# A change to a kernel

A Trainium2 kernel in raw Bass. Each change is traced through the code before it is run; then its result is given, and at the end why.

## The inputs

From the reference program:

~~~python
kernel_name = 'mk_gnn_ffn_d2_gnn_r32_17fb08'
~~~

The reference program's inputs, by name, type and shape:

~~~text
x: float32 [3125, 256]
src: int32 [50000]
dst: int32 [50000]
edge_type_64: int32 [50000]
L0_gnn_W: float32 [256, 256]
L0_gnn_a_src: float32 [8, 32]
L0_gnn_a_dst: float32 [8, 32]
L0_gnn_bias: float32 [256]
L0_ffn_Wr: float32 [256, 8]
L0_ffn_br: float32 [8]
L0_ffn_W1: float32 [8, 256, 512]
L0_ffn_b1: float32 [8, 512]
L0_ffn_W2: float32 [8, 512, 256]
L0_ffn_b2: float32 [8, 256]
L0_ffn_gamma: float32 [256]
L0_ffn_beta: float32 [256]
L1_gnn_query_emb: float32 [256]
L1_gnn_Wq: float32 [256, 256]
L1_gnn_bq: float32 [256]
L1_gnn_Wk: float32 [256, 256]
L1_gnn_bk: float32 [256]
L1_gnn_Wv: float32 [256, 256]
L1_gnn_bv: float32 [256]
L1_gnn_rel_w: float32 [64, 64]
L1_gnn_Wo: float32 [256, 256]
L1_gnn_bo: float32 [256]
L1_gnn_gamma: float32 [256]
L1_gnn_beta: float32 [256]
L1_ffn_router_w: float32 [32, 256]
L1_ffn_router_b: float32 [32]
L1_ffn_W1: float32 [32, 256, 64]
L1_ffn_b1: float32 [32, 64]
L1_ffn_W2: float32 [32, 64, 256]
L1_ffn_b2: float32 [32, 256]
~~~

## The kernel

This version passes the check below. Parts that the changes do not touch are left out, as marked.

~~~python
from contextlib import ExitStack
import numpy as np
import concourse.bass as bass
from concourse import mybir
F32 = mybir.dt.float32
BF16 = mybir.dt.bfloat16
I32 = mybir.dt.int32
U32 = mybir.dt.uint32
ALU = mybir.AluOpType
ACT = mybir.ActivationFunctionType
AX_X = mybir.AxisListType.X
P = 128
N = 3125
E = 50000
D = 256
DC = D // P
WIN = -(-N // P)
# ... lines 18 to 23 left out
BATCH = 16
STEPS = -(-(TILES + WIN - 1) // (2 * BATCH)) * 2 * BATCH
# ... lines 26 to 28 left out
BANK = 512
UNR = 5
# ... lines 31 to 37 left out
H1, F1 = 4, 64
# ... lines 39 to 45 stand in the diff
    def enter(self, i, per, trips, first=0):
        self.entered, self.per, self.trips = self.count, per, trips
        self.at = None if isinstance(i, int) else self.count + (i * per if not first else i * per - first * per)
# ... lines 49 to 54 left out
    def inc(self, ins):
        ins.then_inc(self.sem, 1)
        self.count += 1
    def wait(self):
        self.eng.wait_ge(self.sem, self.value())
    def link(self, ins):
        self.inc(ins)
        self.wait()
# ... lines 63 to 66 left out
def wait(eng, sem, value):
    if not isinstance(value, int) or value > 0:
        eng.wait_ge(sem, value)
class Kernel:
    chain = None
    loads = 0
    def expect_loads(self, n):
        self.loads += n
        return 16 * self.loads
# ... lines 76 to 78 left out
def allocate(ctx, nc, k):
    def dram(name, shape, dt):
        return nc.dram_tensor(name, shape, dt).ap()
    def sb(name, shape, dt=F32):
        return ctx.enter_context(nc.sbuf_tensor(name, shape, dt))
    k.dve_steps = ctx.enter_context(nc.semaphore("dve_steps"))
    k.ln_var = ctx.enter_context(nc.semaphore("ln_var"))
# ... lines 86 to 97 stand in the diff
    k.x_rows = dram("x_rows", [NPAD, D], F32)
# ... lines 99 to 102 left out
    k.iota_col = sb("iota_col", [P, 1])
    k.ones = sb("ones", [P, P])
# ... lines 105 to 120 left out
    def __init__(self, ctx, nc, k, name, turn=0, turns=1):
# ... lines 122 to 126 left out
        self.before, self.turns = k.ln_rounds + turn + 1, turns
# ... lines 128 to 151 left out
        def sb(name, shape, dt=F32):
            return ctx.enter_context(nc.sbuf_tensor(name, shape, dt))
        def ps(name, shape):
            return ctx.enter_context(nc.psum_tensor(name, shape, F32))
        def sem(name):
            return ctx.enter_context(nc.semaphore(name))
        tiles = sb("tiles", [TP, TC, 3, P], I32)
        ends_i = sb("ends_i", [TP, 2, TC], I32)
        ends_w = sb("ends_w", [TP, 2, TC])
        count = sb("count", [TP, TC])
# ... lines 162 to 212 left out
        turned = sem("turned0")
        xt_ready = sem("xt0_ready")
# ... lines 215 to 401 left out
            def turn(w):
                act.wait_ge(turned, w + 1)
                wait(act, mm_done, w + 1 - UNR)
                act.copy(xt[:, w % UNR, :, :], ps_t[w % 2]).then_inc(xt_ready, 1)
            def take(w):
                act.wait_ge(mm_done, w + 1)
                wait(act, h_kept[w // UNR % 2], 32 * (w // XN))
                act.copy(h[:, w % XN, 0:R0], ps_h[w % 2][:, 0:R0])
                act.copy(ad[:, w, :], ps_h[w % 2][:, R0:RW]).then_inc(h_ready, 1)
# ... lines 411 to 450 left out
            def turn(w):
                pe.wait_ge(normed, w + 1)
                wait(pe, xt_ready, w - 1)
                for c in range(DC):
                    mm = pe.transpose(ps_t[w % 2][:, c, :], xn[:, w % XN, c * P:(c + 1) * P], k.ident[:, :])
                mm.then_inc(turned, 1)
# ... lines 457 to 534 left out
GROUP = 4
GROUPS = BATCH // GROUP
BATCHES = STEPS // BATCH
QP = 2
# ... lines 539 to 544 stand in the diff
    def ps(name, shape):
        return ctx.enter_context(nc.psum_tensor(n + name, shape, F32))
    def sem(name):
        return ctx.enter_context(nc.semaphore(n + name))
    R = 3
    two = range(2)
    ring = range(R)
    g = [sb(f"rows{b}", [P, BATCH, R0]) for b in ring]
# ... lines 553 to 559 stand in the diff
    bwd = sb("bwd", [PH, P])
    diff = sb("diff", [PH, P])
# ... lines 562 to 571 left out
    ini2 = sb("ini2", [PH, 2, BATCH])
# ... lines 573 to 581 stand in the diff
    ps_ctx = ps_t[0:PH, A + 2 * BATCH:A + 4 * BATCH]
    ps_fac = ps_t[:, A + 4 * BATCH:A + 4 * BATCH + H]
    look = ps("look", [P, BANK])[:, 0:3 * PH].rearrange("p (s j h) -> p s j h", j=3, h=H)
    steps_in = [sem(f"steps_in{b}") for b in ring]
    rows_in = [sem(f"rows_in{b}") for b in ring]
    masks_ready = sem("masks_ready")
# ... lines 588 to 606 left out
    LAST_BATCH = BATCHES - 1
    BY_ACT = (3,)
# ... lines 609 to 615 stand in the diff
# ... lines 616 to 625 left out
    def _(sp):
# ... lines 627 to 629 left out
        def load_cut(m):
            steps = k.step_cut[m * BATCH:(m + 1) * BATCH, :]
            sp.dma_start(cut[m % R][:, :],
                         steps.unsqueeze(1).to_broadcast([BATCH, H, P + 4])).then_inc(steps_in[m % R], 16)
        def keep_one_hots(m):
            sp.wait_ge(masks_ready, m + 1)
            sp.dma_start(k.step_to[:, m * BATCH * P:(m + 1) * BATCH * P], to_dst[m % R][:, :]).then_inc(kept[m % 2], 16)
            for q in range(GROUPS):
# ... lines 638 to 648 stand in the diff
                load_cut(m + R)
# ... lines 650 to 655 stand in the diff
            if t >= R * BATCH and t % GROUP == 0:
                pool.wait_ge(summed, t - R * BATCH + GROUP)
# ... lines 658 to 668 left out
    def _(v):
# ... lines 670 to 738 left out
        def values(m, q, half, groups=1):
            if q == half == 0:
                v.wait_ge(prob_in_rows, m + 1)
            lo = q * GROUP + half * GROUP // 2
            steps = slice(lo, lo + GROUP // 2)
            vals = g[m % R][:, steps, 0:D].rearrange("p s (h f) -> p s h f", h=H)
            pr = ps_p.rearrange("p (s h) -> p s h", h=H)[:, steps, :]
            ins = v.tensor_tensor(vals, vals, pr.unsqueeze(3).to_broadcast([P, GROUP // 2, H, F]), ALU.mult)
            if half:
                ins.then_inc(hot_ready, groups)
        def add(m, steps, w):
            for s in steps:
# ... lines 751 to 754 left out
# ... lines 755 to 764 stand in the diff
# ... lines 765 to 821 left out
        values(LAST_BATCH, 0, 1, groups=2)
# ... lines 823 to 827 left out
    def _(act):
        def masks(m):
            if m >= BATCHES:
                return
            act.wait_ge(steps_in[m % R], 32 * (m // R + 1))
            wait_kept(act, m - R)
            act.activation(to_dst[m % R][:, :], rel[m % R][:, :], ACT.Abs, scale=-1.0, bias=k.iota_col[:, 0:1]
                           ).then_inc(distances, 1)
            act.wait_ge(distances, m + 1)
            act.activation(to_dst[m % R][:, :], to_dst[m % R][:, :], ACT.Relu, scale=-1.0, bias=k.ones[:, 0:1]
                           ).then_inc(masks_ready, 1)
        def values(m, steps):
            for s in steps:
                row = g[m % R][:, s, :]
                for h in range(H):
                    x = row[:, h * F:(h + 1) * F]
                    ins = act.activation(x, x, ACT.Copy, scale=row[:, D + h:D + h + 1])
            if steps[-1] == BATCH - 1:
                ins.then_inc(msg_ready, 1)
# ... lines 847 to 849 left out
        def probabilities(m):
            act.wait_ge(diff_ready, m + 1)
            act.activation(prob[0:PH, :], diff[:, :], ACT.Exp).then_inc(prob_ready, 1)
# ... lines 853 to 869 stand in the diff
    def _(pe):
# ... lines 871 to 898 left out
        def sums(m, steps):
            for s in steps:
# ... lines 901 to 907 left out
# ... lines 908 to 914 stand in the diff
        turn_probabilities(0)
        look_up(1, load_windows(1), range(BATCH))
# ... lines 917 to 933 stand in the diff
    H, F = H1, F1
    LOTS2 = STEPS // LONG
    PAIRS2 = LONG // QP
    CHUNK = 8
    CHUNKS = STEPS // CHUNK
    CHUNK_PAIRS = CHUNK // QP
# ... lines 940 to 942 left out
    def sb(name, shape, dt=F32):
        return ctx.enter_context(nc.sbuf_tensor(n + name, shape, dt))
    def ps(name, shape):
        return ctx.enter_context(nc.psum_tensor(n + name, shape, F32))
    def sem(name):
        return ctx.enter_context(nc.semaphore(n + name))
    two = range(2)
# ... lines 950 to 952 left out
    spare = k.x[:, :, :].rearrange("p w d -> p (w d)")[:, 0:SPARE * R1].rearrange("p (s r) -> p s r", r=R1)
# ... lines 954 to 959 left out
    def pair_at(t):
        pair = t // QP
        return pair % ROWS_SEMS, 16 * QP * (pair // ROWS_SEMS + 1)
    def pieces(m):
# ... lines 964 to 971 stand in the diff
# ... lines 972 to 983 left out
    node0 = [sb(f"node0_{b}", [H, P]) for b in two]
    ini2 = sb("ini2", [P, 2, LONG])
# ... lines 986 to 992 stand in the diff
# ... lines 993 to 1007 left out
    with_relation = {}
    contexts_made = {}
    ps_t = ps("turned", [P, BANK])
    A = 2 * P
# ... lines 1012 to 1025 stand in the diff
    transposed = sem("transposed")
# ... lines 1027 to 1034 left out
    summed = sem("summed")
# ... lines 1036 to 1042 stand in the diff
        sets = []
# ... lines 1044 to 1054 left out
    def _(sp):
# ... lines 1056 to 1068 stand in the diff
                sp.dma_start(node0[m % 2][:, :], k.step_of[0, m * LONG, :].partition_broadcast(H)
                             ).then_inc(labels_in[b], 16)
        def load_hots(g):
            wait(sp, summed, (g - GROUPS + 1) * GROUP)
# ... lines 1073 to 1142 left out
    @block.vector
# ... lines 1144 to 1160 stand in the diff
            v.wait_ge(looked, m * PAIRS2 + (q + 1))
            keys = rows_at(m * LONG + q * QP, QP)[:, :, 0:D]
            v.tensor_tensor(keys, keys, ps_q[q % 2][:, :, :], ALU.mult).then_inc(look_used, 1)
# ... lines 1164 to 1228 left out
        def add(t, w):
# ... lines 1230 to 1235 left out
            v.tensor_tensor(acc[:, w[t % 8], :], acc[:, w[t % 8], :], psm[t % NB], ALU.add).then_inc(added, 1)
# ... lines 1237 to 1252 stand in the diff
            for q in range(PAIRS2):
# ... lines 1254 to 1272 left out
                elif q == 2:
# ... lines 1274 to 1282 stand in the diff
                    w = load_windows(first, 8)
# ... lines 1284 to 1304 left out
    def _(act):
        def message(t):
# ... lines 1307 to 1309 left out
            for h in range(H):
                x = row[:, D + h * F:D + (h + 1) * F]
                ins = act.activation(x, x, ACT.Copy, scale=row[:, plo + h:plo + h + 1])
# ... lines 1313 to 1316 left out
        def probabilities(m):
# ... lines 1318 to 1324 stand in the diff
                t = m * LONG + lo
                ins = act.copy(rows_at(t, hi - lo)[:, :, plo:plo + H], turned[:, lo:hi, :])
            ins.then_inc(prob_in_rows, 1)
        def take(t):
            if t not in pool_no:
                return
            j = pool_no[t]
            act.wait_ge(summed, t + 1)
            if j >= NS:
                act.wait_ge(added, by_pool[j - NS] + 1)
            act.copy(taken[j % NS][:, :], psm[t % NB]).then_inc(copied, 1)
        for m in range(LOTS2):
            probabilities(m)
            act.wait_ge(prob_in_rows, m + 1)
# ... lines 1339 to 1346 stand in the diff
    def _(pe):
# ... lines 1348 to 1366 stand in the diff
                for j in range(3):
# ... lines 1368 to 1427 left out
def mix_first(nc, k, a):
    with ExitStack() as ctx:
        def sb(name, shape, dt=F32):
            return ctx.enter_context(nc.sbuf_tensor(name, shape, dt))
        def sem(name):
            return ctx.enter_context(nc.semaphore(name))
        two = range(2)
# ... lines 1435 to 1439 left out
        TB = 4
        ps_t = [ctx.enter_context(nc.psum_tensor(f"ps1_t{i}", [P, BANK], F32)) for i in range(TB)]
        ps_n = [ctx.enter_context(nc.psum_tensor(f"ps1_n{c}", [P, BANK], F32))[:, 0:1] for c in range(DC)]
        ln = k.ln_rounds
# ... lines 1444 to 1451 stand in the diff
            sp.dma_start(k.wr[:, :, :], a["L0_ffn_Wr"].rearrange("(c p) e -> p c e", p=P)).then_inc(k.loads_in, 16)
            sp.dma_start(k.br[:, :], a["L0_ffn_br"].unsqueeze(0)).then_inc(k.loads_in, 16)
        @block.vector
        def _(v):
# ... lines 1456 to 1465 left out
            for r in range(WROUNDS):
# ... lines 1467 to 1488 left out
                for j in range(UNR):
                    ins = v.bn_aggr(k.mv1[:, r * UNR + j, :], stats[b][:, j, :])
                    if j < UNR - 1:
                        c.inc(ins)
                ins.then_inc(k.ln_var, 1)
# ... lines 1494 to 1500 stand in the diff
        def _(act):
            def apply(r, j):
                w = r * UNR + j
                act.activation(xn[r % 2][:, j, :], k.x[:, w, :], ACT.Identity, scale=k.rstd[:, w:w + 1],
# ... lines 1505 to 1519 stand in the diff
                        take(r, j - 2)
                take(r, UNR - 2)
                take(r, UNR - 1)
        @block.tensor
        def _(pe):
            for w in range(WIN):
# ... lines 1526 to 1528 left out
# ... lines 1529 to 1538 stand in the diff
CAPACITY = float(-(-N * 5 // (E0 * 4)))
def route_first(nc, k, a):
    with ExitStack() as ctx:
        def sb(name, shape, dt=F32):
            return ctx.enter_context(nc.sbuf_tensor(name, shape, dt))
        def sem(name):
            return ctx.enter_context(nc.semaphore(name))
# ... lines 1546 to 1551 left out
        ps = ctx.enter_context(nc.psum_tensor("ps_route", [P, BANK], F32))
# ... lines 1553 to 1621 left out
def feed_first(nc, k, a):
    with ExitStack() as ctx:
        def sb(name, shape, dt=F32):
            return ctx.enter_context(nc.sbuf_tensor(name, shape, dt))
        def sem(name):
            return ctx.enter_context(nc.semaphore(name))
# ... lines 1628 to 1659 left out
        def _(sp):
# ... lines 1661 to 1668 left out
            for j, name in enumerate("kvq"):
                sp.dma_start(k.wqkv[:, :, j, :], a[f"L1_gnn_W{name}"].rearrange("(c p) f -> p c f", p=P)
                             ).then_inc(k.w_in, 16)
                sp.dma_start(k.bqkv[:, j, :], a[f"L1_gnn_b{name}"].partition_broadcast(P)).then_inc(k.w_in, 16)
# ... lines 1673 to 1680 stand in the diff
            sp.wait_ge(k.w_in, 16 * QKV_LOADS)
# ... lines 1682 to 1731 left out
        def _(v):
# ... lines 1733 to 1760 left out
            for i in range(WROUNDS):
# ... lines 1762 to 1797 left out
                if 0 < i <= NORMED:
                    v.wait_ge(k.ln_std, ln + own_std[i] + 1)
                    c.link(v.reciprocal(rstd3[:, :], std3[:, :]))
                    for j in range(UNR):
                        w = (i - 1) * UNR + j
                        c.inc(v.tensor_scalar(k.xn3[:, w, :], k.x[:, w, :], mv3[:, i - 1, j, 0:1], rstd3[:, j:j + 1],
                                              ALU.subtract, ALU.mult))
                    c.wait()
# ... lines 1806 to 1813 stand in the diff
# ... lines 1814 to 1827 left out
def project_second(nc, k, a):
    with ExitStack() as ctx:
        def sb(name, shape, dt=F32):
            return ctx.enter_context(nc.sbuf_tensor(name, shape, dt))
        def sem(name):
# ... lines 1833 to 1843 stand in the diff
# ... lines 1844 to 1850 left out
        rstd = sb("ln3_rstd", [P, LATE])
        ps_t = [bank(f"ps3_t{i}") for i in range(2)]
# ... lines 1853 to 1860 stand in the diff
        kv_kept = [sem(f"kv_kept{j}") for j in range(2)]
        loaded, all_loaded = k.loads_in, k.expect_loads(2)
# ... lines 1863 to 1918 left out
        def _(v):
            c = k.chain_on(v)
            def statistics():
# ... lines 1922 to 1924 left out
                for j in range(LATE):
                    ins = v.bn_aggr(mv[:, j, :], stats[:, j, :])
# ... lines 1927 to 1938 stand in the diff
                v.tensor_tensor(kv[:, i % KV, :].rearrange("p (a f) -> p a f", a=2),
                                ps_kv[i % 2][:, :].rearrange("p (a f) -> p a f", a=2), b[:, 0:2, :], ALU.add)
                if i >= QR:
                    v.wait_ge(part, part_no[i - QR, 2])
                v.scalar_tensor_tensor(out=q[:, i % QR, :], in0=ps_q[i % 2][:, 0:D], scalar=0.125,
                                       in1=b[:, 2, :], op0=ALU.mult, op1=ALU.add).then_inc(q_ready, 1)
# ... lines 1945 to 1948 left out
            for s in range(WIN + 2):
# ... lines 1950 to 1957 left out
# ... lines 1958 to 1974 stand in the diff
                else:
                    act.wait_ge(q_ready, i + 1)
                act.copy(k.q3[:, i, t, :], q[:, i % QR, :]).then_inc(part, 1)
# ... lines 1978 to 1988 left out
        def _(pe):
# ... lines 1990 to 2001 stand in the diff
# ... lines 2002 to 2012 left out
SLOTS = WIN + E1 - 1
# ... lines 2014 to 2017 left out
def mix_second(nc, k, a):
    with ExitStack() as ctx:
        def sb(name, shape, dt=F32):
            return ctx.enter_context(nc.sbuf_tensor(name, shape, dt))
        def sem(name):
            return ctx.enter_context(nc.semaphore(name))
# ... lines 2024 to 2041 left out
        ps_m = [bank(f"ps4_m{i}") for i in range(2)]
# ... lines 2043 to 2047 left out
        xin_in = [sem(f"xin_in{b}") for b in range(2)]
# ... lines 2049 to 2056 stand in the diff
        normed = sem("normed5")
# ... lines 2058 to 2175 left out
# ... lines 2176 to 2185 stand in the diff
                act.activation(std[:, which, lo:hi], mv[:, which, lo:hi, 1], ACT.Sqrt, bias=k.eps[:, 0:1]
# ... lines 2187 to 2216 left out
        def _(pe):
# ... lines 2218 to 2221 left out
            def turn(bank, src):
                for c in range(DC):
# ... lines 2224 to 2230 stand in the diff
                                   start=(c == 0), stop=(c == DC - 1))
                mm.then_inc(mm_done, 1)
            def multiply_messages(r):
# ... lines 2234 to 2241 stand in the diff
            def logits(r, w):
# ... lines 2243 to 2265 left out
        def sb(name, shape, dt=F32):
            return ctx.enter_context(nc.sbuf_tensor("place_" + name, shape, dt))
        def sem(name):
            return ctx.enter_context(nc.semaphore(name))
        before = sb("before", [P, P])
# ... lines 2271 to 2274 left out
        count = sb("count", [P, E1, WIN])
# ... lines 2276 to 2278 left out
        tiles = sb("tiles_f", [P, E1])
# ... lines 2280 to 2367 left out
def feed_second(nc, k, a, out):
    with ExitStack() as ctx:
        def sb(name, shape, dt=F32):
            return ctx.enter_context(nc.sbuf_tensor(name, shape, dt))
        def sem(name):
            return ctx.enter_context(nc.semaphore(name))
# ... lines 2374 to 2386 left out
        ps_h = [bank(f"ps5_h{i}") for i in range(2)]
# ... lines 2388 to 2395 stand in the diff
        hid_t_ready = sem("hid5_t_ready")
# ... lines 2397 to 2453 left out
        def _(act):
            def take_hidden(t):
                act.wait_ge(hid_turned, t + 1)
# ... lines 2457 to 2466 stand in the diff
            take_hidden(SLOTS - 1)
        @block.tensor
        def _(pe):
            load = experts(pe, "pe_expert")
            pe.wait_ge(k.w_in, 16 * (QKV_LOADS + DC + 3))
# ... lines 2472 to 2487 stand in the diff
                                   start=(c == 0), stop=(c == DC - 1))
# ... lines 2489 to 2507 left out
def build(nc, a, out):
    k = Kernel()
    with ExitStack() as ctx:
        def sb(on, name, shape, dt=F32):
            return on.enter_context(nc.sbuf_tensor(name, shape, dt))
        allocate(ctx, nc, k)
# ... lines 2514 to 2525 stand in the diff
            k.by_dst = sb(stage, "ad0", [P, WIN, 3, H0], BF16)
# ... lines 2527 to 2534 left out
            feed_first(nc, k, a)
# ... lines 2536 to 2543 stand in the diff
            k.lg = sb(stage, "logits", [P, WIN, E1])
# ... lines 2545 to 2573 left out
~~~

## The check

Each version is built for the chip and then run in the instruction-level simulator with its race detector on. The run must end, and the outputs must be finite and agree with the reference within bounds. A version can fail by a data race, a semaphore race, a deadlock, NaN or inf, wrong values, a read of memory that it has not written, or a refusal by the build. The simulator fills memory that was never written with NaN and refuses most reads of bytes that still belong to an earlier tile.

## Change 1, to the kernel above

~~~diff
--- before.py
+++ after.py
@@ -39,7 +39,7 @@
 LONG = 2 * BATCH
 R1 = 2 * D
 X_LOADS = 5
-QKV_LOADS = X_LOADS + 11
+QKV_LOADS = X_LOADS + 9
 class Chain:
     def __init__(self, eng, sem, count=0):
         self.eng, self.sem, self.count, self.at = eng, sem, count, None
@@ -86,12 +86,16 @@
     k.ln_std = ctx.enter_context(nc.semaphore("ln_std"))
     k.ln_rounds = 0
     k.loads_in = ctx.enter_context(nc.semaphore("loads_in"))
+    k.tile_turned = ctx.enter_context(nc.semaphore("tile_turned"))
+    k.tile_copied = ctx.enter_context(nc.semaphore("tile_copied"))
+    k.tiles = 0
     k.edge_rows = dram("edge_rows", [TROWS, 3 * P], I32)
     k.step_rel = dram("step_rel", [STEPS + BATCH, P], BF16)
     k.step_typ = dram("step_typ", [STEPS + BATCH, P], BF16)
     k.step_cut = dram("step_cut", [STEPS, P + 4], F32)
     k.step_to = dram("step_to", [P, STEPS * P], BF16)
     k.step_of = dram("step_of", [P, STEPS, P], F32)
+    k.step_rels = dram("step_rels", [P, STEPS, F1], F32)
     k.h_rows = dram("h_rows", [NPAD, R0], F32)
     k.kv_rows = dram("kv_rows", [NPAD, R1], F32)
     k.xin1_rows = dram("xin1_rows", [NPAD, D], F32)
@@ -539,6 +543,7 @@
 PAIRS = BATCH // QP
 def edges_first(nc, k, a, ctx, accs):
     H, F, PH = H0, F0, BATCH * H0
+    HOTS = (2 + 2 * BATCH) * F1
     n = "e0_"
     def sb(name, shape, dt=F32):
         return ctx.enter_context(nc.sbuf_tensor(n + name, shape, dt))
@@ -553,7 +558,8 @@
     rel = [sb(f"rel{b}", [P, BATCH * P], BF16) for b in ring]
     cut = [sb(f"cut{b}", [PH, P + 4]) for b in ring]
     to_dst = [sb(f"to_dst{b}", [P, BATCH * P], BF16) for b in ring]
-    of_dst = [sb(f"of_dst{q}", [P, GROUP, P]) for q in range(GROUPS)]
+    hots = k.acc1[:, :, :].rearrange("p w r -> p (w r)")[:, HOTS:HOTS + BATCH * P].rearrange("p (s e) -> p s e", e=P)
+    of_dst = [hots[:, q * GROUP:(q + 1) * GROUP, :] for q in range(GROUPS)]
     sc = sb("scores", [P, BATCH, H])
     sc2 = sb("scores2", [P, BATCH, H])
     fwd = sb("fwd", [PH, P])
@@ -573,9 +579,17 @@
     ini = sb("ini", [PH, 2])
     fac = sb("fac", [P, H])
     bias = sb("bias", [P, D])
+    typ_no = sb("typ_no", [P, 1])
+    spare = k.acc1[:, :, :].rearrange("p w r -> p (w r)")
+    relw, rel_r = spare[:, 0:F1], spare[:, F1:2 * F1]
+    rel3 = sb("rel3", [P, 3, F1], BF16)
+    to_typ = [sb(f"to_typ{b}", [P, BATCH // 2 * P], BF16) for b in two]
+    rels = [spare[:, (2 + b * BATCH) * F1:(2 + (b + 1) * BATCH) * F1].rearrange("p (s f) -> p s f", f=F1) for b in two]
     NB = 5
     psm = [ps(f"sum{b}", [P, BANK])[:, 0:R0] for b in range(NB)]
-    ps_p = ps("probabilities", [P, BANK])[:, 0:PH]
+    of_edges = ps("probabilities", [P, BANK])
+    ps_p = of_edges[:, 0:PH]
+    ps_rel = of_edges[:, PH:PH + GROUP * F1].rearrange("p (s f) -> p s f", f=F1)
     ps_t = ps("turned", [P, BANK])
     A = 2 * P
     ps_tip = ps_t[0:H, A:A + 2 * BATCH]
@@ -609,7 +623,14 @@
     BY_POOL = {(m, q): j * 2 + i + 1 for j, m in enumerate((LAST_BATCH - 1, LAST_BATCH)) for i, q in enumerate((1, 2))}
     kept = [sem(f"one_hots_kept{j}") for j in two]
     PER_BATCH = 16 * (1 + GROUPS)
-    bias_in, all_bias_in = k.loads_in, k.expect_loads(1)
+    weights_in, all_weights_in = k.loads_in, k.expect_loads(3)
+    typ_in = [sem(f"types_in{b}") for b in two]
+    typ_far = sem("type_distances")
+    typ_ready = sem("types_ready")
+    related = sem("related")
+    rel_copied = sem("relations_copied")
+    rel_kept = [sem(f"relations_kept{b}") for b in two]
+    rel_split = {}
     def wait_kept(eng, m):
         if m >= 0:
             eng.wait_ge(kept[m % 2], PER_BATCH * (m // 2 + 1))
@@ -638,11 +659,27 @@
                 sp.wait_ge(hot_ready, m * GROUPS + q + 1)
                 at = m * BATCH + q * GROUP
                 sp.dma_start(k.step_of[:, at:at + GROUP, :], of_dst[q][:, :, :]).then_inc(kept[m % 2], 16)
+        def load_types(m):
+            for half in two:
+                steps = slice(m * BATCH + half * BATCH // 2, m * BATCH + (half + 1) * BATCH // 2)
+                sp.dma_start(to_typ[m % 2][half * F1:(half + 1) * F1, :],
+                             k.step_typ[steps, :].rearrange("s e -> (s e)").partition_broadcast(F1)
+                             ).then_inc(typ_in[m % 2], 16)
+        def keep_relations(m):
+            sp.wait_ge(rel_copied, (m + 1) * GROUPS)
+            sp.dma_start(k.step_rels[:, m * BATCH:(m + 1) * BATCH, :], rels[m % 2][:, :, :]).then_inc(rel_kept[m % 2], 16)
         for m in ring:
             load_rel(m)
             load_cut(m)
-        sp.dma_start(bias[:, :], a["L0_gnn_bias"].partition_broadcast(P)).then_inc(bias_in, 16)
+        for half in two:
+            sp.dma_start(relw[half * F1:(half + 1) * F1, :], a["L1_gnn_rel_w"]).then_inc(weights_in, 16)
+        for m in two:
+            load_types(m)
+        sp.dma_start(bias[:, :], a["L0_gnn_bias"].partition_broadcast(P)).then_inc(weights_in, 16)
         for m in range(BATCHES):
+            keep_relations(m)
+            if m + 2 < BATCHES:
+                load_types(m + 2)
             if m + R < BATCHES:
                 sp.wait_ge(diff_ready, m + 1)
                 load_rel(m + R)
@@ -650,6 +687,7 @@
             keep_one_hots(m)
         for m in (BATCHES - 2, BATCHES - 1):
             wait_kept(sp, m)
+            sp.wait_ge(rel_kept[m % 2], 16 * (m // 2 + 1))
     @block.gpsimd
     def _(pool):
         for t in range(STEPS):
@@ -755,10 +793,20 @@
                 v.tensor_tensor(acc[:, w[s], :], acc[:, w[s], :], psm[t % NB], ALU.add).then_inc(added, 1)
         def add_bias(r):
             at = slice(r * UNR, (r + 1) * UNR)
-            v.wait_ge(bias_in, all_bias_in)
             c.inc(v.tensor_tensor(k.x[:, at, :], k.x[:, at, :], bias[:, :].unsqueeze(1).to_broadcast([P, UNR, D]),
                                   ALU.add))
         load_windows = windows(v, "dve_w")
+        c.link(v.tensor_scalar(typ_no[:, :], k.iota_col[:, 0:1], float(F1), -float(F1), ALU.is_ge, ALU.mult))
+        c.link(v.tensor_tensor(typ_no[:, :], typ_no[:, :], k.iota_col[:, 0:1], ALU.add))
+        rel_split["types"] = c.count
+        v.wait_ge(weights_in, all_weights_in)
+        c.link(v.tensor_scalar(relw[:, :], relw[:, :], 0.2, None, ALU.mult))
+        c.link(v.tensor_copy(rel3[:, 0, :], relw[:, :]))
+        c.link(v.tensor_tensor(rel_r[:, :], relw[:, :], rel3[:, 0, :], ALU.subtract))
+        c.link(v.tensor_copy(rel3[:, 1, :], rel_r[:, :]))
+        c.link(v.tensor_tensor(rel_r[:, :], rel_r[:, :], rel3[:, 1, :], ALU.subtract))
+        c.link(v.tensor_copy(rel3[:, 2, :], rel_r[:, :]))
+        rel_split["parts"] = c.count
         c.inc(v.memset(run[:, 0:1], NEG))
         c.inc(v.memset(back[:, :], NEG))
         c.inc(v.memset(ctxt[:, :, :], NEG))
@@ -853,17 +901,43 @@
             act.wait_ge(prob_turned, m + 1)
             act.copy(g[m % R][:, :, D:D + H],
                      ps_p.rearrange("p (s h) -> p s h", h=H)).then_inc(prob_in_rows, 1)
+        def type_masks(m):
+            if m >= BATCHES:
+                return
+            act.wait_ge(typ_in[m % 2], 32 * (m // 2 + 1))
+            act.activation(to_typ[m % 2][:, :], to_typ[m % 2][:, :], ACT.Abs, scale=-1.0, bias=typ_no[:, 0:1]
+                           ).then_inc(typ_far, 1)
+            act.wait_ge(typ_far, m + 1)
+            act.activation(to_typ[m % 2][:, :], to_typ[m % 2][:, :], ACT.Relu, scale=-1.0, bias=k.ones[:, 0:1]
+                           ).then_inc(typ_ready, 1)
+        def take_relations(m, q):
+            act.wait_ge(related, m * GROUPS + q + 1)
+            if m >= 2 and q == 0:
+                act.wait_ge(rel_kept[m % 2], 16 * (m // 2))
+            act.copy(rels[m % 2][:, q * GROUP:(q + 1) * GROUP, :], ps_rel).then_inc(rel_copied, 1)
         masks(0)
         masks(1)
+        act.wait_ge(k.dve_steps, rel_split["types"])
+        type_masks(0)
+        for q in range(GROUPS):
+            take_relations(0, q)
+        type_masks(1)
         fall_factor(0)
         probabilities(0)
         for m in range(LAST_BATCH):
             masks(m + 2)
+            type_masks(m + 2)
             act.wait_ge(prob_in_rows, m + 1)
-            values(m, range(12, 14))
+            values(m, range(12, 13))
+            take_relations(m + 1, 0)
+            values(m, range(13, 14))
             fall_factor(m + 1)
-            values(m, range(14, 16))
+            values(m, range(14, 15))
+            take_relations(m + 1, 1)
+            values(m, range(15, 16))
+            take_relations(m + 1, 2)
             probabilities(m + 1)
+            take_relations(m + 1, 3)
         act.wait_ge(prob_in_rows, BATCHES)
         values(LAST_BATCH, range(12, 16))
     @block.tensor
@@ -908,7 +982,21 @@
                 wait(pe, added, t - NB + 1)
                 pe.matmul(psm[t % NB], of_dst[q][:, s % GROUP, :], g[m % R][:, s, :], start=True, stop=True
                           ).then_inc(summed, 1)
+        def relate(m, q):
+            if q == 0:
+                pe.wait_ge(typ_ready, m + 1)
+            wait(pe, rel_copied, m * GROUPS + q)
+            for t in range(GROUP):
+                s = q * GROUP + t
+                typ, at = slice(s // 8 * F1, (s // 8 + 1) * F1), s % 8 * P
+                for j in range(3):
+                    mm = pe.matmul(ps_rel[:, t, :], to_typ[m % 2][typ, at:at + P], rel3[typ, j, :],
+                                   start=(j == 0), stop=(j == 2))
+            mm.then_inc(related, 1)
         look_up(0, load_windows(0), range(BATCH))
+        pe.wait_ge(k.dve_steps, rel_split["parts"])
+        for q in range(GROUPS):
+            relate(0, q)
         turn_scores(0)
         turn_tips(0)
         turn_context(0)
@@ -917,17 +1005,22 @@
         for m in range(LAST_BATCH):
             turn_scores(m + 1)
             sums(m, range(0, 2))
+            relate(m + 1, 0)
             turn_tips(m + 1)
             sums(m, range(2, 5))
             w = load_windows(m + 2) if m + 2 < BATCHES else None
             sums(m, range(5, 6))
+            relate(m + 1, 1)
             for s in range(6, 14):
                 sums(m, range(s, s + 1))
                 if s == 7:
                     turn_context(m + 1)
                 look_up(m + 2, w, range(2 * (s - 6), 2 * (s - 6) + 2))
+                if s == 9:
+                    relate(m + 1, 2)
             turn_probabilities(m + 1)
             sums(m, range(14, BATCH))
+            relate(m + 1, 3)
         pe.wait_ge(prob_in_rows, BATCHES)
         sums(LAST_BATCH, range(BATCH))
 def edges_second(nc, k, ctx, acc):
@@ -964,8 +1057,8 @@
         cuts = [s for s in range(QP, LONG, QP) if (m * LONG + s + SHIFT) % SLOTS2 in (0, OWN)]
         return list(zip([0] + cuts, cuts + [LONG]))
     to_dst = [sb(f"to_dst{b}", [P, CHUNK * P], BF16) for b in two]
-    to_typ = [sb(f"to_typ{b}", [P, CHUNK * P], BF16) for b in two]
-    typ_no = sb("typ_no", [P, 1])
+    RR = 2
+    rels = [sb(f"rels{b}", [P, CHUNK, F]) for b in range(RR)]
     cut = [sb(f"cut{b}", [P, P + 4]) for b in two]
     of_dst = [sb(f"of_dst{q}", [P, GROUP, P]) for q in range(GROUPS)]
     sc2 = sb("scores2", [P, LONG, H])
@@ -986,7 +1079,7 @@
     ini = sb("ini", [P, 2])
     fac = sb("fac", [P, H])
     MW = H + D
-    NB = 3
+    NB, LAG = 5, 3
     FAC = MW + 4
     bank = [ps(f"sum{b}", [P, BANK]) for b in range(NB)]
     psm = [b[:, 0:MW] for b in bank]
@@ -1012,14 +1105,11 @@
     ps_tip = ps_t[0:H, A:A + 2 * LONG]
     ps_ctx = ps_t[:, A + 2 * LONG:A + 4 * LONG]
     ps_q = [ps(f"query{b}", [P, QP, D]) for b in two]
-    ps_r = [ps(f"relation{b}", [P, BANK])[:, 0:QP * F].rearrange("p (s f) -> p s f", f=F) for b in two]
     labels_in = [sem(f"labels_in{b}") for b in two]
     cut_in = sem("cut_in")
     hot_in = [sem(f"hot_in{q}") for q in range(GROUPS)]
     rows_in = [sem(f"rows_in{j}") for j in range(ROWS_SEMS)]
     x_back, all_back = k.loads_in, k.expect_loads(1)
-    masks_ready = sem("masks_ready")
-    related = sem("related")
     looked = sem("looked")
     look_used = sem("look_used")
     scored = sem("scored")
@@ -1036,7 +1126,7 @@
     copied = sem("copied")
     added = sem("added")
     def labels_of(h):
-        loads = sum(1 if u % 2 else 4 if u * CHUNK % LONG == 0 else 3 for u in range(h % 2, h + 1, 2))
+        loads = sum(3 if u * CHUNK % LONG == 0 else 2 for u in range(h % 2, h + 1, 2))
         return labels_in[h % 2], 16 * loads
     block = ctx.enter_context(nc.Block())
     def windows(eng, name):
@@ -1056,13 +1146,8 @@
         def load_labels(h):
             b = h % 2
             sp.dma_start(to_dst[b][:, :], k.step_to[:, h * CHUNK * P:(h + 1) * CHUNK * P]).then_inc(labels_in[b], 16)
-            if b:
-                return
-            for half in two:
-                steps = slice((h + half) * CHUNK, (h + half + 1) * CHUNK)
-                sp.dma_start(to_typ[h // 2 % 2][half * F:(half + 1) * F, :],
-                             k.step_typ[steps, :].rearrange("s e -> (s e)").partition_broadcast(F)
-                             ).then_inc(labels_in[b], 16)
+            wait(sp, look_used, (h - 1) * CHUNK_PAIRS)
+            sp.dma_start(rels[h % RR][:, :, :], k.step_rels[:, h * CHUNK:(h + 1) * CHUNK, :]).then_inc(labels_in[b], 16)
             m = h * CHUNK // LONG
             if h * CHUNK % LONG == 0:
                 wait(sp, summed, m * LONG - 2 * LONG)
@@ -1144,17 +1229,16 @@
     def _(v):
         c = k.chain_on(v)
         load_windows = windows(v, "dve_win")
-        def masks(h):
-            v.wait_ge(*labels_of(h))
-            typ = to_typ[h // 2 % 2]
-            v.tensor_scalar(typ[:, :], typ[:, :], typ_no[:, 0:1], None, ALU.is_equal).then_inc(masks_ready, 1)
         def score_add(m, q):
             t = m * LONG + q * QP
             keys = rows_at(t, QP)[:, :, 0:D].rearrange("p s (h f) -> p s h f", h=H)
             at, count = pair_at(t)
-            v.wait_ge(related, m * PAIRS2 + (q + 1))
+            h, s = t // CHUNK, t % CHUNK
+            if s == 0:
+                v.wait_ge(*labels_of(h))
             v.wait_ge(rows_in[at], count)
-            c.inc(v.tensor_tensor(keys, keys, ps_r[q % 2].unsqueeze(2).to_broadcast([P, QP, H, F]), ALU.add))
+            c.inc(v.tensor_tensor(keys, keys, rels[h % RR][:, s:s + QP, :].unsqueeze(2).to_broadcast([P, QP, H, F]),
+                                  ALU.add))
             with_relation[m * PAIRS2 + q] = c.count
         def score_multiply(m, q):
             v.wait_ge(k.dve_steps, with_relation[m * PAIRS2 + q])
@@ -1237,16 +1321,11 @@
         c.link(v.memset(run[:, 0:1], NEG))
         c.link(v.memset(back[:, :], NEG))
         c.inc(v.memset(acc[:, :, :], 0.0))
-        c.link(v.tensor_scalar(typ_no[:, :], k.iota_col[:, 0:1], float(F), -float(F), ALU.is_ge, ALU.mult))
-        c.link(v.tensor_tensor(typ_no[:, :], typ_no[:, :], k.iota_col[:, 0:1], ALU.add))
-        masks(0)
         for q in range(PAIRS2):
             score_add(0, q)
             if q:
                 score_reduce(0, q - 1)
             score_multiply(0, q)
-            if q in (5, 13):
-                masks(q // 4 + 1)
         w = None
         for m in range(LOTS2):
             more = m + 1 < LOTS2
@@ -1274,9 +1353,6 @@
                     context_rows(m, made)
                 elif q == 3:
                     made = reduce_contexts(made)
-                ahead = (m + 1) * LONG // CHUNK + q // 4 + 1
-                if q % 8 == 5 and ahead < CHUNKS:
-                    masks(ahead)
                 if more:
                     score_multiply(m + 1, q)
                 if first >= 0 and first % 8 == 0:
@@ -1318,7 +1394,7 @@
             act.wait_ge(diff_ready, m + 1)
             act.activation(prob[:, :], diff[:, :], ACT.Exp).then_inc(prob_ready, 1)
             if m:
-                take(m * LONG - NB)
+                take(m * LONG - LAG)
             act.wait_ge(transposed, 2 * m + 2)
             turned = ps_t[:, P:2 * P].rearrange("p (s h) -> p s h", h=H)
             for lo, hi in pieces(m):
@@ -1339,8 +1415,8 @@
             for s in range(LONG):
                 t = m * LONG + s
                 message(t)
-                if s > NB:
-                    take(t - NB)
+                if s > LAG:
+                    take(t - LAG)
             if m + 1 < LOTS2:
                 fall_factor(m + 1)
     @block.tensor
@@ -1348,19 +1424,9 @@
         load_windows = windows(pe, "pe_win")
         def look(m, q):
             h, pair = m * LONG // CHUNK + q // CHUNK_PAIRS, m * PAIRS2 + q
-            typ = slice(h % 2 * F, (h % 2 + 1) * F)
             if q % CHUNK_PAIRS == 0:
-                pe.wait_ge(masks_ready, h // 2 + 1)
                 pe.wait_ge(*labels_of(h))
             w = load_windows(m * LONG + q * QP, QP)
-            if pair >= 2:
-                pe.wait_ge(k.dve_steps, with_relation[pair - 2])
-            for t in range(QP):
-                s = q % CHUNK_PAIRS * QP + t
-                for j in range(3):
-                    mm = pe.matmul(ps_r[q % 2][:, t, :], to_typ[h // 2 % 2][typ, s * P:(s + 1) * P],
-                                   k.by_typ[typ, j, :], start=(j == 0), stop=(j == 2))
-            mm.then_inc(related, 1)
             wait(pe, look_used, pair - 1)
             for t in range(QP):
                 s = q % CHUNK_PAIRS * QP + t
@@ -1444,8 +1510,7 @@
         k.ln_rounds += WROUNDS
         shifted = []
         normed = sem("normed1")
-        turned = sem("turned1")
-        xt_ready = sem("xt1_ready")
+        before, k.tiles = k.tiles, k.tiles + WIN
         block = ctx.enter_context(nc.Block())
         @block.sync
         def _(sp):
@@ -1494,7 +1559,7 @@
             scale_of(WROUNDS - 1)
             c.wait()
             shift_of(WROUNDS - 1)
-            v.wait_ge(turned, WIN)
+            v.wait_ge(k.tile_turned, before + WIN)
             for dc in range(DC):
                 c.inc(v.tensor_copy(k.total[:, dc:dc + 1], ps_n[dc]))
         @block.scalar
@@ -1505,15 +1570,15 @@
                                bias=shift[r % 2][:, j:j + 1]).then_inc(normed, 1)
             def take(r, j):
                 w = r * UNR + j
-                act.wait_ge(turned, w + 1)
+                act.wait_ge(k.tile_turned, before + w + 1)
                 act.copy(k.xt[:, :, w * P:(w + 1) * P], ps_t[w % TB][:, 0:D].rearrange("p (c n) -> p c n", c=DC)
-                         ).then_inc(xt_ready, 1)
+                         ).then_inc(k.tile_copied, 1)
             for r in range(WROUNDS):
                 act.wait_ge(k.ln_var, ln + r + 1)
                 act.activation(std[r % 2][:, :], k.mv1[:, r * UNR:(r + 1) * UNR, 1], ACT.Sqrt, bias=k.eps[:, 0:1]
                                ).then_inc(k.ln_std, 1)
                 act.wait_ge(k.dve_steps, shifted[r])
-                wait(act, turned, (r - 1) * UNR)
+                wait(act, k.tile_turned, before + (r - 1) * UNR)
                 for j in range(UNR):
                     apply(r, j)
                     if j > 1:
@@ -1529,10 +1594,10 @@
                 for dc in range(DC):
                     pe.matmul(ps_n[dc], of[0:rows, dc * P:(dc + 1) * P], k.ones[0:rows, 0:1], start=(w == 0),
                               stop=(w == WIN - 1))
-                wait(pe, xt_ready, w - TB + 1)
+                wait(pe, k.tile_copied, before + w - TB + 1)
                 for dc in range(DC):
                     mm = pe.transpose(ps_t[w % TB][:, dc * P:(dc + 1) * P], of[:, dc * P:(dc + 1) * P], k.ident[:, :])
-                mm.then_inc(turned, 1)
+                mm.then_inc(k.tile_turned, 1)
 TOP = 2
 E0, HID = 8, 512
 FC = HID // P
@@ -1673,8 +1738,6 @@
             for c in range(DC):
                 sp.dma_start(k.q01[:, c:c + 1], a["L1_gnn_query_emb"][c * P:(c + 1) * P]
                              .rearrange("(p o) -> p o", o=1)).then_inc(k.w_in, 16)
-            for half in range(2):
-                sp.dma_start(k.relw[half * F1:(half + 1) * F1, :], a["L1_gnn_rel_w"]).then_inc(k.w_in, 16)
             sp.wait_ge(zeros_ready, 2)
             sp.dma_start(k.sorted_rows[:, :].rearrange("(s p) d -> p s d", p=P),
                          zeros[:, :].unsqueeze(1).to_broadcast([P, SLOTS, COMB])).then_inc(k.w_in, 16)
@@ -1806,8 +1869,7 @@
                 if i == WROUNDS - 2:
                     v.wait_ge(k.w_in, 16 * QKV_LOADS)
                     c.inc(v.tensor_scalar(k.q01[:, :], k.q01[:, :], 0.1, None, ALU.mult))
-                    c.inc(v.tensor_scalar(k.bqkv[:, 2, :], k.bqkv[:, 2, :], 0.125, None, ALU.mult))
-                    c.link(v.tensor_scalar(k.relw[:, :], k.relw[:, :], 0.2, None, ALU.mult))
+                    c.link(v.tensor_scalar(k.bqkv[:, 2, :], k.bqkv[:, 2, :], 0.125, None, ALU.mult))
 def feed_forward_tensors(ctx, nc, k):
     def sb(name, shape, dt=F32):
         return ctx.enter_context(nc.sbuf_tensor(name, shape, dt))
@@ -1833,11 +1895,10 @@
             return ctx.enter_context(nc.semaphore(name))
         def bank(name):
             return ctx.enter_context(nc.psum_tensor(name, [P, BANK], F32))
-        w, b, q01, relw = k.wqkv, k.bqkv, k.q01, k.relw
+        w, b, q01 = k.wqkv, k.bqkv, k.q01
         EARLY = NORMED * UNR
         LATE = WIN - EARLY
         KV, QR = 2 * UNR, 6
-        rel_r = sb("rel_r", [2 * F1, F1])
         xn = sb("xn2", [P, LATE, D])
         xb = sb("xb2", [P, 2 * UNR, D])
         bo = sb("bo", [P, D])
@@ -1853,8 +1914,7 @@
         ps_kv = [bank(f"ps3_kv{i}") for i in range(2)]
         ps_q = [bank(f"ps3_q{i}") for i in range(2)]
         normed = sem("normed3")
-        turned = sem("turned3")
-        xt_ready = sem("xt3_ready")
+        before, k.tiles = k.tiles, k.tiles + WIN
         mm_done = sem("mm3_done")
         q_ready = sem("q_ready")
         xb_kept = [sem(f"xb_kept{j}") for j in range(2)]
@@ -1927,12 +1987,6 @@
                     if j < LATE - 1:
                         c.inc(ins)
                 ins.then_inc(k.ln_var, 1)
-            def relations():
-                c.link(v.tensor_copy(k.rel3[:, 0, :], relw[:, :]))
-                c.link(v.tensor_tensor(rel_r[:, :], relw[:, :], k.rel3[:, 0, :], ALU.subtract))
-                c.link(v.tensor_copy(k.rel3[:, 1, :], rel_r[:, :]))
-                c.link(v.tensor_tensor(rel_r[:, :], rel_r[:, :], k.rel3[:, 1, :], ALU.subtract))
-                c.link(v.tensor_copy(k.rel3[:, 2, :], rel_r[:, :]))
             def take(i):
                 v.wait_ge(mm_done, i + 1)
                 wait(v, kv_kept[i // UNR % 2], 32 * (i // KV))
@@ -1958,17 +2012,15 @@
                 elif s <= LATE:
                     v.tensor_scalar(xn[:, s - 1, :], k.x[:, EARLY + s - 1, :], mv[:, s - 1, 0:1], rstd[:, s - 1:s],
                                     ALU.subtract, ALU.mult).then_inc(normed, 1)
-                elif s == LATE + 1:
-                    relations()
         @block.scalar
         def _(act):
             def take(i):
-                act.wait_ge(turned, i + 1)
+                act.wait_ge(k.tile_turned, before + i + 1)
                 wait(act, mm_done, i + 1 - UNR)
                 for c in range(DC):
                     ins = act.activation(xt[:, i % UNR, c, :], ps_t[i % 2][:, c * P:(c + 1) * P], ACT.Identity,
                                          bias=q01[:, c:c + 1])
-                ins.then_inc(xt_ready, 1)
+                ins.then_inc(k.tile_copied, 1)
             def take_part(i, t):
                 if t:
                     act.wait_ge(rest, rest_no[i, t - 1])
@@ -1990,12 +2042,12 @@
             def turn(i):
                 if i >= EARLY:
                     pe.wait_ge(normed, i + 1 - EARLY)
-                wait(pe, xt_ready, i - 1)
+                wait(pe, k.tile_copied, before + i - 1)
                 for c in range(DC):
                     mm = pe.transpose(ps_t[i % 2][:, c * P:(c + 1) * P], normal(i)[:, c * P:(c + 1) * P], k.ident[:, :])
-                mm.then_inc(turned, 1)
+                mm.then_inc(k.tile_turned, 1)
             def multiply(i):
-                pe.wait_ge(xt_ready, i + 1)
+                pe.wait_ge(k.tile_copied, before + i + 1)
                 wait(pe, q_ready, i - 1)
                 for c in range(DC):
                     pe.matmul(ps_kv[i % 2][:, :], xt[:, i % UNR, c, :], w[:, c, 0:2, :].rearrange("p a f -> p (a f)"),
@@ -2049,8 +2101,7 @@
         rwt_t = sem("rw_turned")
         rwt_ready = sem("rwt_ready")
         msg = sem("msg1")
-        m_turned = sem("messages_turned")
-        m_used = sem("messages_used")
+        before, k.tiles = k.tiles, k.tiles + WIN
         mm_done = sem("mm4_done")
         z_done = sem("z1_done")
         shift_ready = sem("shift_ready")
@@ -2176,10 +2227,10 @@
         def _(act):
             def take_messages(r):
                 for w in range(*GROUPS_OF[r]):
-                    act.wait_ge(m_turned, w + 1)
+                    act.wait_ge(k.tile_turned, before + w + 1)
                     wait(act, mm_done, w - RING + 1)
                     act.copy(mt[:, w % RING, :, :], ps_m[w % 2][:, 0:D].rearrange("p (c n) -> p c n", c=DC)
-                             ).then_inc(m_used, 1)
+                             ).then_inc(k.tile_copied, 1)
             def deviation(which, r, count):
                 lo, hi = GROUPS_OF[r]
                 act.wait_ge(var_ready, ln + count)
@@ -2224,7 +2275,7 @@
                     mm = pe.transpose(bank[:, c * P:(c + 1) * P], src[:, c * P:(c + 1) * P], k.ident[:, :])
                 return mm
             def multiply(w):
-                pe.wait_ge(m_used, w + 1)
+                pe.wait_ge(k.tile_copied, before + w + 1)
                 wait(pe, z_done, w // 2 - 2)
                 for c in range(DC):
                     mm = pe.matmul(ps_y[w // 2 % 3][:, w % 2 * D:(w % 2 + 1) * D], mt[:, w % RING, c, :], wo[:, c, :],
@@ -2234,8 +2285,8 @@
                 lo, hi = GROUPS_OF[r]
                 pe.wait_ge(msg, r + 1)
                 for w in range(lo, hi):
-                    wait(pe, m_used, w - 1)
-                    turn(ps_m[w % 2], k.acc1[:, w, H1:H1 + D]).then_inc(m_turned, 1)
+                    wait(pe, k.tile_copied, before + w - 1)
+                    turn(ps_m[w % 2], k.acc1[:, w, H1:H1 + D]).then_inc(k.tile_turned, 1)
                     if w > lo:
                         multiply(w - 1)
                 multiply(hi - 1)
@@ -2388,8 +2439,7 @@
         ps_y = [bank(f"ps5_y{i}") for i in range(2)]
         rows_in = [sem(f"rows5_in{j}") for j in range(FLIGHT)]
         hid_set = sem("hid5_set")
-        turned = sem("turned5")
-        xt_ready = sem("xt5_ready")
+        before, k.tiles = k.tiles, k.tiles + SLOTS
         up = sem("up5")
         hid_ready = sem("hid5_ready")
         hid_turned = sem("hid5_turned")
@@ -2457,10 +2507,10 @@
                 wait(act, down, t - HR + 1)
                 act.activation(hid_t[t % HR][:, :], ps_h[t % 2][:, 0:P], ACT.Relu).then_inc(hid_t_ready, 1)
             for t in range(SLOTS):
-                act.wait_ge(turned, t + 1)
+                act.wait_ge(k.tile_turned, before + t + 1)
                 wait(act, up, t - HR + 1)
                 act.copy(xt[t % HR][:, :, :], ps_t[t % 2][:, 0:D].rearrange("p (c n) -> p c n", c=DC)
-                         ).then_inc(xt_ready, 1)
+                         ).then_inc(k.tile_copied, 1)
                 if t >= 2:
                     take_hidden(t - 2)
             take_hidden(SLOTS - 2)
@@ -2472,16 +2522,16 @@
             e = {}
             def turn(t):
                 pe.wait_ge(rows_in[t % FLIGHT], 16 * (t // FLIGHT + 1))
-                wait(pe, xt_ready, t - 1)
+                wait(pe, k.tile_copied, before + t - 1)
                 for c in range(DC):
                     mm = pe.transpose(ps_t[t % 2][:, c * P:(c + 1) * P], rows[t % IN][:, D + c * P:D + (c + 1) * P],
                                       k.ident[:, :])
-                mm.then_inc(turned, 1)
+                mm.then_inc(k.tile_turned, 1)
             def raise_rows(t):
                 if t % LOAD == 0:
                     for j, x in enumerate(load(t)):
                         e[t + j] = x
-                pe.wait_ge(xt_ready, t + 1)
+                pe.wait_ge(k.tile_copied, before + t + 1)
                 wait(pe, hid_ready, t - 1)
                 for c in range(DC):
                     mm = pe.matmul(ps_u[t % 2][:, 0:HID1], xt[t % HR][:, c, :], k.w1_1[:, c, e[t], :],
@@ -2514,12 +2564,10 @@
         k.w_in = ctx.enter_context(nc.semaphore("w_in"))
         k.acc1 = sb(ctx, "acc1", [P, WIN, H1 + D])
         flat = k.acc1[:, :, :].rearrange("p w r -> p (w r)")
-        lo, mid, hi = DC * 3 * D, (DC + 1) * 3 * D, (DC + 1) * 3 * D + DC
+        lo, mid, normal = DC * 3 * D, (DC + 1) * 3 * D, (DC + 1) * 3 * D + DC
         k.wqkv = flat[:, 0:lo].rearrange("p (c j f) -> p c j f", c=DC, j=3)
         k.bqkv = flat[:, lo:mid].rearrange("p (j f) -> p j f", j=3)
-        k.q01 = flat[:, mid:hi]
-        k.relw = flat[:, hi:hi + F1]
-        normal = hi + F1
+        k.q01 = flat[:, mid:normal]
         assert normal + NORMED * UNR * D <= WIN * (H1 + D)
         k.xn3 = flat[:, normal:normal + NORMED * UNR * D].rearrange("p (w d) -> p w d", d=D)
         with ExitStack() as stage:
@@ -2536,8 +2584,7 @@
         with ExitStack() as stage:
             with ExitStack() as inner:
                 k.q3 = sb(inner, "q3", [P, WIN, 3, D], BF16)
-                k.rel3 = sb(inner, "rel3", [2 * F1, 3, F1], BF16)
-                k.by_dst, k.by_typ = k.q3, k.rel3
+                k.by_dst = k.q3
                 project_second(nc, k, a)
                 edges_second(nc, k, inner, k.acc1)
             k.comb = sb(stage, "comb", [P, WIN, COMB])
~~~

### Trace

1. The hunks, in order.
- `QKV_LOADS` goes from +11 to +9.
- `tile_turned`, `tile_copied`, `k.tiles` and DRAM `step_rels` are new.
- In `edges_first`, `of_dst`, `relw`, `rel_r` and `rels` become views of `k.acc1`. `rel3`, `to_typ` and `typ_no` are new. `ps_rel` shares the bank of `ps_p`.
- New semaphores are `typ_in`, `typ_far`, `typ_ready`, `related`, `rel_copied` and `rel_kept`. `bias_in` becomes `weights_in` with three loads.
- SP gains `load_types` and `keep_relations`. DVE gains the split of `relw`, ACT gains `type_masks` and `take_relations`, and PE gains `relate`.
- `edges_second` loses `to_typ`, `ps_r` and `masks`, and gains `rels`. `NB` becomes 5 and `LAG` is 3.
- Four phases share the tile semaphores. `relw` and `rel3` leave `build`.

2. Load counts. The `w_in` loads that remain are six for k, v and q, two for `q01` and one for `sorted_rows`, which makes 9. In `edges_first`, two `relw` loads plus the bias make 3, as `expect_loads(3)` says. `add_bias` loses its wait, but DVE meets `v.wait_ge(weights_in, all_weights_in)` earlier in its own stream.

3. Space in `acc1`. A row has 25 * 260 = 6500 floats. `relw` takes 0:64, `rel_r` 64:128, `rels` 128:2176, and the one-hots 2176:4224. They are disjoint and inside. SP's closing waits on `kept` and `rel_kept` finish their DMAs before `feed_first` loads `wqkv` into the same bytes. In SBUF, 8 KiB of `of_dst` leaves and about 4.4 KiB arrives. In `edges_second`, 4 KiB replaces 4 KiB. PSUM there is 5 + 1 + 2 = 8 banks.

4. Are the types ready? `typ_no` is p, less 64 for p >= 64, and ACT waits `rel_split["types"]`. `type_masks(m)` waits `32 * (m // 2 + 1)`, two loads per batch. The new load for m+2 follows `rel_copied >= (m + 1) * GROUPS`, so PE has finished with `to_typ[m % 2]`. `relw` is split into three bf16 parts with a link after each, and PE waits `rel_split["parts"]`. The output is [edge, f], as `step_rels` expects.

5. Can `rels` be overwritten early? Batch 2 waits `rel_kept[0] >= 16`, which is batch 0's store. Batch 24 waits 16 * 12, which is batch 22's. The line `act.wait_ge(rel_kept[m % 2], 16 * (m // 2))` closes it.

6. Deadlock in the first batches. PE runs `look_up(0)`, then `relate(0, 0..3)`, each after the previous copy. ACT runs `type_masks(0)` and then the four copies. SP's first `load_types(2)` comes after `rel_copied >= 4`. For m = 0 in the loop, `type_masks(2)` needs that load, and SP reaches it.
For a middle batch, `type_masks(m + 2)` needs SP past `keep_one_hots(m - 1)`. `masks(m + 2)` already waits on `kept` for m-1, so no new dependence is added.
`relate(m + 1, 2)` at s = 9 waits for the copy of group 1, which ACT makes after `fall_factor(m + 1)`. `turn_context(m + 1)` was issued at s = 7, before it. What else `fall_factor` needs is left out. The last group is copied after `probabilities`, and its matmul needs only group 2's copy. No cycle shows.

7. Who else touches the bank of `ps_rel`? `ps_p = of_edges[:, 0:PH]` and `ps_rel = of_edges[:, PH:PH + GROUP * F1]` lie in one 2 KiB bank, on all 128 partitions. PE writes `ps_rel`. ACT reads `ps_p` in `probabilities`. DVE reads `ps_p` in every `values(m, q, half)`. The Trainium skill's PSUM page states that a TensorE write and a ScalarE or VectorE read of one bank and quadrant collide even on disjoint columns, and that hardware does not arbitrate.

8. Does a wait keep them apart? Take `relate(m + 1, 3)`. It follows `turn_probabilities(m + 1)` on PE and waits only for `rel_copied >= (m + 1) * 4 + 3`, group 2's copy. ACT makes that copy before `probabilities(m + 1)`, whose `act.copy(..., ps_p...)` starts once `prob_turned` arrives. PE goes on through `sums(m, range(14, BATCH))` to the matmuls on `ps_rel`; none of the printed waits names `prob_in_rows >= m + 2`.
Now `relate(m + 1, 0)`. PE issues it after `sums(m, range(0, 2))`, which need only group 0 of DVE's `values`. Its waits are `typ_ready` and `rel_copied`, both from ACT. DVE still has groups 1 and 2 of batch m to multiply from `ps_p`. Nothing printed orders those reads with the twelve matmuls.

9. Does the written-bits rule add harm? `start=True` clears bits over the bank and leaves the data of `ps_p`. `ps_p` holds finished transposes, and each of the four slots closes its three matmuls before the next starts. The values stay right by that route, so the exposure is the collision alone.

10. `edges_second` labels. Even h loads `to_dst` and `rels`, plus `node0` at multiples of 4; odd h loads two. `labels_of` counts 3 or 2 accordingly. `wait(sp, look_used, (h - 1) * CHUNK_PAIRS)` comes after all pairs of chunk h-2, so `rels[h % 2]` is free. At h = 51 it is 200. The callers of `load_labels` are left out. The removed links on `typ_no` also covered `memset(acc)`; `score_multiply` waits a later count of the same chain, which covers it.

11. `LAG` keeps the old 3 in `take`, while `psm[t % NB]` uses five banks. The shared tile semaphores rise by WIN per phase, and by SLOTS in the last. With `before` = 0, mix_first's r = 0 gives -5, which `wait` skips. In project_second, i = 0 gives 24, already reached. Those lines agree.

12. The buffers, counts and layouts hold on the printed lines. The one access without an ordering is PE writing `ps_rel` while DVE or ACT reads `ps_p` in the same bank, met from batch 0 onward. The forecast is a PSUM bank conflict. The main doubt is whether the detector compares banks or only overlapping bytes, since the columns are disjoint.

Verdict before the run: it fails with a data race (chance of passing: 46 in 100).

### Result

The version failed with a data race.

~~~text
PsumBankConflict: PSUM bank conflict (core 0): DVE READ(e0_probabilities) and the earlier PE WRITE(e0_probabilities) both use PSUM bank 5, partitions 0-31, and nothing orders them: the earlier instruction is PE instruction #248 and engine DVE is only synchronized with PE instructions through #234.
Prior Instruction I-10177 :  PE Matmult out=[dt.float32@e0_probabilities_set+320:[[512, 128], [1, 64]]] in=[dt.bfloat16@e0_rel3_set+128:[[192, 64], [1, 64]], dt.bfloat16@e0_to_typ1_set+384:[[1024, 64], [1, 128]]] start_tensor_calc=False stop_tensor_calc=True tile_size=(64, 128) tile_position=(0, 0)  update:S[e0_related]++1
Current Instruction I-2785 : DVE TensorTensor out=[dt.float32@e0_rows0_set+1056:[[4224, 128], [264, 2], [1, 256]]] in=[dt.float32@e0_rows0_set+1056:[[4224, 128], [264, 2], [1, 256]], dt.float32@e0_probabilities_set+32:[[512, 128], [1, 16], [0, 32]]] op=AluOpType.mult 
~~~

## Trying a fix

Step 8, second case: PE's write at `e0_probabilities` +320 from `to_typ1` +384 ends `relate(1, 0)`. DVE's read at +32 into `rows0` +1056 is `values(0, 1, 0)`. The repair takes `values` off the bank, then orders step 8's first case by `prob_in_rows`.

~~~diff
--- before.py
+++ after.py
@@ -781,5 +781,5 @@
             steps = slice(lo, lo + GROUP // 2)
             vals = g[m % R][:, steps, 0:D].rearrange("p s (h f) -> p s h f", h=H)
-            pr = ps_p.rearrange("p (s h) -> p s h", h=H)[:, steps, :]
+            pr = g[m % R][:, steps, D:D + H]
             ins = v.tensor_tensor(vals, vals, pr.unsqueeze(3).to_broadcast([P, GROUP // 2, H, F]), ALU.mult)
             if half:
@@ -1021,4 +1021,5 @@
             turn_probabilities(m + 1)
             sums(m, range(14, BATCH))
+            pe.wait_ge(prob_in_rows, m + 2)
             relate(m + 1, 3)
         pe.wait_ge(prob_in_rows, BATCHES)
~~~

`values` already waits for `prob_in_rows`, after which the rows hold the same probabilities in `D:D + H`, so DVE leaves the bank. The new wait follows `turn_probabilities(m + 1)`, which ACT's copy needs, so it should not deadlock. That `turn_probabilities` waits for `prob_ready`, and so for group 2's copy, is likely but left out. Faults in `edges_second`, such as the `look_used` wait, may have been hidden; the odds favour a pass. Chance of passing: 75 in 100.

The patched version passed the check.

The run confirms that no unordered bank access was left for the check, which also met no deadlock; the patched version was not run on a chip. The patch cures the fault: in the printed lines DVE no longer uses the bank, and the wait orders the last group after ACT's copy. It gives up starting `relate(m + 1, 3)` before that copy. The two edits were not tested apart. Batch numbers 0 and 1 were inferred, and that `turn_probabilities` waits for `prob_ready` rests on left-out lines.

## Why change 1 failed

The deciding rule, in the message and on the Trainium skill's PSUM page, is that accesses of two engines to one bank and quadrant need an order even at disjoint columns. Before the change `ps_p` was alone in its bank, so DVE's multiplies met no other matmul output there. A chip would be exposed too: the page describes `PSUM_COLLISION` and wrong reads when the accesses overlap in time.

The trace in hindsight. Step 8 decided it: its second case is the kind of pair in the message. Step 7 supplied the bank rule.

Step 7 lists the readers of `ps_p` but leaves out ACT's read of `ps_rel` in `take_relations`. The skill's page counts two reads by different engines as a collision as well, so "The one access without an ordering" in step 12 is too narrow: that read could also meet DVE's multiplies. The patched version removes this pair too, since DVE has left the bank.

The statement in step 8 that the first `sums` need "only group 0" rests on left-out waits, as does part of step 6 on `fall_factor`. The message supports the former, since the group 1 read is unordered with the matmul. The doubt in step 12 about banks or bytes is settled: the columns are disjoint, yet the check refused them. The other pair in step 8, `relate(m + 1, 3)` against ACT's copy of `ps_p`, was not reported; the patched version orders it with a wait on `prob_in_rows`.

To carry over. When a new matmul output is packed into spare columns of a PSUM bank, list every engine's accesses to that bank in the same 32-partition quadrants, reads of the new columns included, and find what orders each two accesses by different engines. Disjoint columns do not remove the conflict; different quadrants do.
